# A change to a kernel

A Trainium2 kernel in Tile for eight cores. Each change is traced through the code before it is run; then its result is given, and at the end why.

## The inputs

From the reference program:

~~~python
kernel_name = 'mk_xattn_ffn_d1_seqx_r4_e2babb'
~~~

The reference program's inputs, by name, type and shape, before any split over the cores:

~~~text
x: bfloat16 [8, 512, 256]
ctx_1024: bfloat16 [8, 1601, 256]
L0_xattn_Wq: bfloat16 [256, 256]
L0_xattn_Wk: bfloat16 [256, 256]
L0_xattn_Wv: bfloat16 [256, 256]
L0_xattn_Wo: bfloat16 [256, 256]
L0_ffn_gate_w: bfloat16 [16, 256]
L0_ffn_Wg: bfloat16 [16, 512, 256]
L0_ffn_Wu: bfloat16 [16, 512, 256]
L0_ffn_Wd: bfloat16 [16, 256, 512]
L0_ffn_Ws_g: bfloat16 [512, 256]
L0_ffn_Ws_u: bfloat16 [512, 256]
L0_ffn_Ws_d: bfloat16 [256, 512]
~~~

## The kernel

This version passes the check below.

~~~python
import ml_dtypes
import numpy as np
import concourse.bass as bass
import concourse.tile as tile
from concourse import mybir
BF = mybir.dt.bfloat16
F16 = mybir.dt.float16
F32 = mybir.dt.float32
ALU = mybir.AluOpType
ACTF = mybir.ActivationFunctionType
AX = mybir.AxisListType
L, D, S, H, E, FF = 512, 256, 1601, 16, 16, 512
NS = 13
CAP = 64
CHS = [(0, 256), (256, 128), (384, 128)]
def input_shard_spec():
    ax = ("core_a", "core_b", "hbm")
    return {"x": (ax, None, None), "ctx_1024": (ax, None, None)}
def _consts(nc):
    p = np.arange(128)
    bf = np.zeros((128, 128 + 64 + 128 + 128), np.float32)
    bf[:, 0:128] = np.eye(128)
    bf[:, 128:192] = np.arange(1, 65)[None]
    bf[:, 192:320] = (p[:, None] <= p[None, :])
    bf[:, 320:448] = 1.0
    f = np.zeros((128, 128 + 8 + 32), np.float32)
    f[:, 0:128] = np.eye(128)
    f[:, 128] = np.where((p // 16) % 2 == 1, -1.0, 0.0)
    f[:, 136:168] = np.stack([p < 64, p >= 64], -1)[:, None, None, :].repeat(8, 1).repeat(2, 2).reshape(128, 32)
    return (nc.inline_tensor(bf.astype(ml_dtypes.bfloat16), name="cbf"),
            nc.inline_tensor(f, name="cf32"))
def kernel(tc, ins, outs):
    nc = tc.nc
    x, ctx = ins["x"], ins["ctx_1024"]
    out = outs[0]
    cbf_d, cf_d = _consts(nc)
    from contextlib import ExitStack
    es = ExitStack()
    with es:
        per = es.enter_context(tc.tile_pool(name="per", bufs=1))
        wk = es.enter_context(tc.tile_pool(name="wk", bufs=2))
        att_es = ExitStack()
        att = att_es.enter_context(tc.tile_pool(name="att", bufs=1))
        xr = per.tile([128, 4, D], BF, name="xr")
        nc.scalar.dma_start(out=xr[:], in_=x[0].rearrange("(t p) d -> p t d", p=128))
        cbf = per.tile([128, 448], BF, name="cbf")
        cf = per.tile([128, 168], F32, name="cf")
        mh = per.tile([128, 1], F32, name="mh")
        nc.gpsimd.memset(mh[:], -0.5)
        nc.gpsimd.dma_start(out=cf[:], in_=cf_d[:, :])
        nc.gpsimd.dma_start(out=cbf[:], in_=cbf_d[:, :])
        idb, iota1, tri, onesb = cbf[:, 0:128], cbf[:, 128:192], cbf[:, 192:320], cbf[:, 320:448]
        idf, mq, halfm = cf[:, 0:128], cf[:, 128:129], cf[:, 136:168]
        mhalf = mh[:]
        KC = [(0, 512), (512, 1024), (1024, 1536), (1536, S)]
        ctxT = [att.tile([128, 2, 512 if i < 3 else 80], BF, name=f"ctxT{i}") for i in range(4)]
        WkT = att.tile([128, 2, D], BF, name="WkT")
        WqT = att.tile([128, 2, D], BF, name="WqT")
        WvT = att.tile([128, 2, D], BF, name="WvT")
        gwT = per.tile([128, 2, E], BF, name="gwT")
        WsgT = per.tile([128, 2, FF], BF, name="WsgT")
        WsuT = per.tile([128, 2, FF], BF, name="WsuT")
        WsdT = per.tile([128, 4, D], BF, name="WsdT")
        wo_n = att.tile([128, 2, D], BF, name="wo_n")
        WgT = per.tile([128, 2, E * FF], BF, name="WgT")
        WuT = per.tile([128, 2, E * FF], BF, name="WuT")
        WdT = per.tile([128, 4, E * D], BF, name="WdT")
        tr = nc.sync.dma_start_transpose
        tr(out=WkT[:], in_=ins["L0_xattn_Wk"][:, :])
        nc.scalar.dma_start_transpose(out=WqT[:], in_=ins["L0_xattn_Wq"][:, :])
        tr(out=ctxT[0][:], in_=ctx[0, 0:512, :])
        nc.scalar.dma_start_transpose(out=WvT[:], in_=ins["L0_xattn_Wv"][:, :])
        tr(out=ctxT[1][:], in_=ctx[0, 512:1024, :])
        tr(out=ctxT[2][:], in_=ctx[0, 1024:1536, :])
        tr(out=ctxT[3][:, :, 0:64], in_=ctx[0, 1536:1600, :])
        with nc.allow_non_contiguous_dma(reason="one context row into columns"):
            nc.gpsimd.dma_start(out=ctxT[3][:, :, 64:65],
                                in_=ctx[0, 1600:1601, :].rearrange("o (k p) -> p k o", p=128))
        nc.gpsimd.dma_start(out=wo_n[:], in_=ins["L0_xattn_Wo"].rearrange("(k p) c -> p k c", p=128))
        tr(out=gwT[:], in_=ins["L0_ffn_gate_w"][:, :])
        tr(out=WsgT[:], in_=ins["L0_ffn_Ws_g"][:, :])
        tr(out=WsuT[:], in_=ins["L0_ffn_Ws_u"][:, :])
        tr(out=WsdT[:], in_=ins["L0_ffn_Ws_d"][:, :])
        Wgf = ins["L0_ffn_Wg"].rearrange("e f d -> (e f) d")
        Wuf = ins["L0_ffn_Wu"].rearrange("e f d -> (e f) d")
        Wdf = ins["L0_ffn_Wd"].rearrange("e d f -> (e d) f")
        for i in range(8):
            a, b = i * 2 * FF, (i + 1) * 2 * FF
            tr(out=WgT[:, :, a:b], in_=Wgf[a:b, :])
            tr(out=WuT[:, :, a:b], in_=Wuf[a:b, :])
            a, b = i * 2 * D, (i + 1) * 2 * D
            tr(out=WdT[:, :, a:b], in_=Wdf[a:b, :])
        vt = [att.tile([128, 2, H, 32], BF, name=f"vt{i}") for i in range(7)]
        x1 = [per.tile([128, D], F32, name=f"x1_{i}") for i in range(4)]
        hnb = per.tile([128, 4, D], BF, name="hnb")
        hTh = [per.tile([128, 2, 128], BF, name=f"hTh{i}") for i in range(4)]
        hTl = [att.tile([128, 2, 128], BF, name=f"hTl{i}") for i in range(4)]
        psm = per.tile([128, 4, E], F32, name="psm")
        pTa = att.tile([E, 384], F32, name="pTa")
        pTb = att.tile([E, 128], F32, name="pTb")
        topa = att.tile([E, 64], F32, name="topa")
        topb = att.tile([E, 64], F32, name="topb")
        wrk = [att.tile([E, 384], F32, name=f"wrk{i}") for i in range(2)]
        thr = per.tile([E, 1], F32, name="thr")
        WoTd = per.tile([128, 4, D], BF, name="WoTd")
        wod = att.tile([128, 2, 4, 128], BF, name="wod")
        ones_c = att.tile([128, 1], BF, name="ones_c")
        nc.gpsimd.memset(ones_c[:], 1.0)
        vsum = [att.tile([128, 1], F32, name=f"vsum{g}") for g in range(4)]
        def layernorm_stats(src, nt):
            st = wk.tile([128, nt, 6], F32, name="st", tag="st")
            mv = wk.tile([128, nt, 2], F32, name="mv", tag="mv")
            for t in range(nt):
                nc.vector.bn_stats(out=st[:, t, :], in_=src[:, t, :])
                nc.vector.bn_aggr(out=mv[:, t, :], in_=st[:, t, :])
            ve = wk.tile([128, nt], F32, name="ve", tag="ve")
            rs = wk.tile([128, nt], F32, name="rs", tag="rs")
            nc.vector.tensor_scalar(out=ve[:], in0=mv[:, :, 1], scalar1=1e-5, scalar2=None, op0=ALU.add)
            nc.gpsimd.tensor_tensor(out=rs[:], in0=ve[:], in1=mhalf.to_broadcast([128, nt]), op=ALU.pow)
            return mv, rs
        ET = mybir.EngineType
        ps_a = es.enter_context(tc.tile_pool(name="ps_a", bufs=2, space=bass.MemoryType.PSUM))
        ps_b = es.enter_context(tc.tile_pool(name="ps_b", bufs=1, space=bass.MemoryType.PSUM))
        ps_o = es.enter_context(tc.tile_pool(name="ps_o", bufs=1, space=bass.MemoryType.PSUM))
        ps_p = es.enter_context(tc.tile_pool(name="ps_p", bufs=1, space=bass.MemoryType.PSUM))
        rr = [0]
        def scbank(nm="sc"):
            rr[0] += 1
            if rr[0] % 3 == 0:
                return ps_b.tile([128, 2, 512], F32, name=nm, tag="scb")
            return ps_a.tile([128, 2, 512], F32, name=nm, tag="sca")
        with tc.tile_pool(name="pp", bufs=7) as pp, \
             tc.tile_pool(name="kq", bufs=1) as kq, \
             tc.tile_pool(name="oe", bufs=1) as oe, \
             tc.manual_schedule(engines={ET.PE, ET.Activation, ET.DVE}):
            WkD = [att.tile([128, 2, 4, 2, 16], BF, name=f"WkD{g}") for g in range(4)]
            WqD = [att.tile([128, 2, 4, 2, 16], BF, name=f"WqD{g}") for g in range(4)]
            def dup(dst, srcT, g, eng):
                for k in range(2):
                    v = srcT[:, k, 64 * g:64 * g + 64].rearrange("d (h c) -> d h c", c=16)
                    eng.tensor_copy(out=dst[g][:, k], in_=v.unsqueeze(2).to_broadcast([128, 4, 2, 16]))
            def pbank(big, nm):
                if big:
                    return scbank(nm)[:, 0, :]
                t = ps_p.tile([128, 512], F32, name=nm, tag="pp")
                return t[:, :]
            kts = {}
            qts = {}
            def kproj(g, ci, big=False, act=False):
                n = KC[ci][1] - KC[ci][0]
                ps = pbank(big, "kps")[:, 0:n]
                for k in range(2):
                    nc.tensor.matmul(ps, lhsT=WkD[g][:, k], rhs=ctxT[ci][:, k, 0:n], start=(k == 0), stop=(k == 1))
                kt = kq.tile([128, n], F16, name=f"kt{ci}", tag=f"kt{g}_{ci}")
                if act:
                    nc.scalar.copy(out=kt[:], in_=ps)
                else:
                    nc.vector.tensor_copy(out=kt[:], in_=ps)
                kts[g, ci] = kt
            xnT = [att.tile([128, 2, 2, ln], BF, name=f"xnT{c}") for c, (_, ln) in enumerate(CHS)]
            lnst = {}
            def ln1_s(c):
                a, ln = CHS[c]
                lnst[c] = layernorm_stats(xr[:, a // 128:(a + ln) // 128, :], ln // 128)
            def ln1_t(c, t, act=False):
                a, ln = CHS[c]
                mv, rs = lnst[c]
                xn = wk.tile([128, D], F32, name="xn", tag="xn")
                nc.vector.tensor_scalar(out=xn[:], in0=xr[:, a // 128 + t, :], scalar1=mv[:, t, 0:1],
                                        scalar2=rs[:, t:t + 1], op0=ALU.subtract, op1=ALU.mult)
                tp = pbank(act, "xtp")
                for k in range(2):
                    nc.tensor.transpose(tp[:, 128 * k:128 * k + 128], xn[:, 128 * k:128 * k + 128], idf)
                tv = tp[:, 0:256].rearrange("d (k t) -> d k t", k=2)
                sl = slice(t * 128, (t + 1) * 128)
                if act:
                    nc.scalar.copy(out=xnT[c][:, 0, :, sl], in_=tv)
                else:
                    nc.vector.tensor_copy(out=xnT[c][:, 0, :, sl], in_=tv)
                nc.vector.tensor_sub(out=xnT[c][:, 1, :, sl], in0=tv, in1=xnT[c][:, 0, :, sl])
            def qproj(g, c, big=False):
                n = CHS[c][1]
                ps = pbank(big, "qps")[:, 0:n]
                m = 0
                for k in range(2):
                    for hl in range(2):
                        nc.tensor.matmul(ps, lhsT=WqD[g][:, k], rhs=xnT[c][:, hl, k, :], start=(m == 0), stop=(m == 3))
                        m += 1
                hi = wk.tile([128, 256], F16, name="qhi", tag="qhi")
                nc.vector.tensor_copy(out=hi[:, 0:n], in_=ps)
                qt = kq.tile([128, n], F16, name="qt", tag=f"qt{g}_{c}")
                nc.vector.scalar_tensor_tensor(out=qt[:], in0=hi[:, 0:n], scalar=mq, in1=ps, op0=ALU.mult, op1=ALU.add)
                qts[g, c] = qt
            def vproj(i, big=False, act=False):
                ps = pbank(big, "vps")
                n = 128 if i < 6 else 65
                ng = 2 if i < 6 else 1
                for a in range(ng):
                    s = 2 * i + a
                    for k in range(2):
                        nc.tensor.matmul(ps[0:n, 256 * a:256 * a + 256],
                                         lhsT=ctxT[s // 4][:, k, (s % 4) * 128:(s % 4) * 128 + n], rhs=WvT[:, k, :],
                                         start=(k == 0), stop=(k == 1))
                psv = ps[0:n, 0:256 * ng].rearrange("s (a h c) -> s a h c", a=ng, h=H)
                if act:
                    nc.scalar.copy(out=vt[i][0:n, 0:ng, :, 0:16], in_=psv)
                else:
                    nc.vector.tensor_copy(out=vt[i][0:n, 0:ng, :, 0:16], in_=psv)
                nc.vector.tensor_sub(out=vt[i][0:n, 0:ng, :, 16:32], in0=psv, in1=vt[i][0:n, 0:ng, :, 0:16])
            def vs_item(g):
                ps = pbank(False, "vsps")
                for s in range(NS):
                    m = 128 if s < 12 else 65
                    nc.tensor.matmul(ps[:, 0:1], lhsT=vt[s // 2][0:m, s % 2, 4 * g:4 * g + 4, :], rhs=ones_c[0:m, :],
                                     start=(s == 0), stop=(s == 12))
                nc.vector.tensor_copy(out=vsum[g][:], in_=ps[:, 0:1])
            def prep_wo():
                for k in range(2):
                    src = wo_n[:, k, :].rearrange("o (g h c) -> o g h c", g=4, h=4)
                    dst = wod[:, k, :, :].rearrange("o g (h r c) -> o g h r c", h=4, r=2)
                    for r in range(2):
                        nc.gpsimd.tensor_copy(out=dst[:, :, :, r, :], in_=src)
            def wo_tr(g):
                t = ps_p.tile([128, 1024], BF, name="wotp", tag="pp")
                for k in range(2):
                    nc.tensor.transpose(t[:, 128 * k:128 * k + 128], wod[:, k, g, :], idb)
                nc.vector.tensor_scalar(out=WoTd[:, g, :], in0=t[:, 0:256], scalar1=0.5, scalar2=None, op0=ALU.mult)
            ohl = {}
            pend = []
            def units(c):
                ln = CHS[c][1]
                per_u = 512 // ln
                sl = list(range(NS - 1))
                gr = [sl[i:i + per_u] for i in range(0, NS - 1, per_u)] + [[NS - 1]]
                return [(g, c, ln, sp) for g in range(4) for sp in gr]
            ots = {}
            def issue_av():
                (g, c, ln, sp), pts = pend.pop(0)
                if (g, c) not in ots:
                    ots[g, c] = ps_o.tile([128, 512], F32, name="ot", tag="o")
                ot = ots[g, c]
                for ai, s in enumerate(sp):
                    m = 128 if s < 12 else 65
                    for j in range(4):
                        nc.tensor.matmul(ot[32 * j:32 * j + 32, 0:ln], lhsT=vt[s // 2][0:m, s % 2, 4 * g + j, :],
                                         rhs=pts[j // 2][0:m, j % 2, ai * ln:(ai + 1) * ln],
                                         start=(s == 0), stop=(s == 12), skip_group_check=True)
                if sp[-1] == 12:
                    oh = oe.tile([128, ln], BF, name=f"oh{g}", tag=f"oh{g}{ln}")
                    ol = oe.tile([128, ln], BF, name=f"ol{g}", tag=f"ol{g}{ln}")
                    nc.vector.tensor_scalar(out=oh[:], in0=ot[:, 0:ln], scalar1=vsum[g][:], scalar2=None, op0=ALU.add)
                    nc.vector.scalar_tensor_tensor(out=ol[:], in0=ot[:, 0:ln], scalar=vsum[g][:], in1=oh[:],
                                                   op0=ALU.add, op1=ALU.subtract)
                    ohl[g, c] = (oh, ol)
            def run_unit(u, items, lag):
                g, c, ln, sp = u
                m = 128 if sp[0] < 12 else 65
                ns = len(sp)
                qt = qts[g, c]
                pts = []
                for p2 in range(2):
                    sc = scbank()
                    for ai, s in enumerate(sp):
                        for hh in range(2):
                            j = 2 * p2 + hh
                            nc.tensor.matmul(sc[0:m, hh, ai * ln:(ai + 1) * ln],
                                             lhsT=kts[g, s // 4][32 * j:32 * j + 32, (s % 4) * 128:(s % 4) * 128 + m],
                                             rhs=qt[32 * j:32 * j + 32, :], start=True, stop=True,
                                             tile_position=(32 * j, 0))
                    pt = pp.tile([128, 2, 512], F16, name="pt", tag="pt")
                    nc.scalar.activation(out=pt[0:m, :, 0:ns * ln], in_=sc[0:m, :, 0:ns * ln], func=ACTF.Tanh, scale=0.125)
                    pts.append(pt)
                pend.append((u, pts))
                while len(pend) > lag:
                    issue_av()
                for fn in items:
                    fn()
            def post_a(c, t):
                a = CHS[c][0]
                ps = pbank(False, "x1ps")
                n = 0
                for g in range(4):
                    for src in ohl[g, c]:
                        nc.tensor.matmul(ps[:, 0:D], lhsT=src[:, t * 128:(t + 1) * 128],
                                         rhs=WoTd[:, g, :], start=(n == 0), stop=(n == 7))
                        n += 1
                tt = a // 128 + t
                nc.vector.tensor_add(out=x1[tt][:], in0=ps[:, 0:D], in1=xr[:, tt, :])
            hns = {}
            def post_n(tt):
                st = wk.tile([128, 6], F32, name="st2", tag="st2")
                mv = wk.tile([128, 2], F32, name="mv2", tag="mv2")
                nc.vector.bn_stats(out=st[:], in_=x1[tt][:])
                nc.vector.bn_aggr(out=mv[:], in_=st[:])
                ve = wk.tile([128, 1], F32, name="ve2", tag="ve2")
                rs = wk.tile([128, 1], F32, name="rs2", tag="rs2")
                nc.vector.tensor_scalar(out=ve[:], in0=mv[:, 1:2], scalar1=1e-5, scalar2=None, op0=ALU.add)
                nc.gpsimd.tensor_tensor(out=rs[:], in0=ve[:], in1=mhalf, op=ALU.pow)
                hns[tt] = (mv, rs)
            def post_h(tt):
                mv, rs = hns[tt]
                hn = wk.tile([128, D], F32, name="hn", tag="xn")
                nc.vector.tensor_scalar(out=hn[:], in0=x1[tt][:], scalar1=mv[:, 0:1],
                                        scalar2=rs[:], op0=ALU.subtract, op1=ALU.mult)
                nc.gpsimd.tensor_copy(out=hnb[:, tt, :], in_=hn[:])
                tp = pbank(False, "htp")
                for k in range(2):
                    nc.tensor.transpose(tp[:, 128 * k:128 * k + 128], hn[:, 128 * k:128 * k + 128], idf)
                tv = tp[:, 0:256].rearrange("d (k t) -> d k t", k=2)
                nc.vector.tensor_copy(out=hTh[tt][:], in_=tv)
                nc.vector.tensor_sub(out=hTl[tt][:], in0=tv, in1=hTh[tt][:])
            zs = {}
            def post_c1(tts):
                nt = len(tts)
                lgp = pbank(False, "lg")
                for i, tt in enumerate(tts):
                    n = 0
                    for k in range(2):
                        for src in (hTh[tt], hTl[tt]):
                            nc.tensor.matmul(lgp[:, i * E:(i + 1) * E], lhsT=src[:, k, :], rhs=gwT[:, k, :],
                                             start=(n == 0), stop=(n == 3))
                            n += 1
                lg = lgp[:, 0:nt * E].rearrange("p (t e) -> p t e", t=nt)
                z = wk.tile([128, nt, E], F32, name="z", tag=f"z{nt}")
                mx = wk.tile([128, nt], F32, name="mx", tag=f"mx{nt}")
                nc.vector.reduce_max(out=mx[:], in_=lg, axis=AX.X)
                nc.vector.tensor_sub(out=z[:], in0=lg, in1=mx[:].unsqueeze(2).to_broadcast([128, nt, E]))
                zs[tts[0]] = z
            def post_c2(tts):
                nt = len(tts)
                z = zs[tts[0]]
                sa = wk.tile([128, 2, nt, E], F32, name="sa", tag=f"sa{nt}")
                nc.scalar.activation(out=sa[:, 1], in_=z[:], func=ACTF.Sigmoid, scale=-1.0)
                nc.scalar.activation(out=sa[:, 0], in_=z[:], func=ACTF.Sigmoid)
                ri = wk.tile([128, nt, E], F32, name="ri", tag=f"ri{nt}")
                nc.vector.reciprocal(out=ri[:], in_=sa[:, 1])
                ee = wk.tile([128, nt, E], F32, name="ee", tag=f"ee{nt}")
                nc.vector.tensor_mul(out=ee[:], in0=sa[:, 0], in1=ri[:])
                s8 = wk.tile([128, nt, 16], F32, name="s8", tag=f"s8{nt}")
                nc.vector.tensor_add(out=s8[:, :, 0:8], in0=ee[:, :, 0:8], in1=ee[:, :, 8:16])
                for (o, n, d) in ((0, 4, 8), (8, 2, 12), (12, 1, 14)):
                    v = s8[:, :, o:o + 2 * n].rearrange("p t (n two) -> p t n two", two=2)
                    nc.vector.tensor_add(out=s8[:, :, d:d + n], in0=v[:, :, :, 0], in1=v[:, :, :, 1])
                nc.vector.reciprocal(out=s8[:, :, 15], in_=s8[:, :, 14])
                nc.vector.tensor_mul(out=psm[:, tts[0]:tts[0] + nt, :], in0=ee[:],
                                     in1=s8[:, :, 15:16].to_broadcast([128, nt, E]))
            def post_d(tts, dst, off):
                nt = len(tts)
                pt = pbank(False, "ptp")
                for i, tt in enumerate(tts):
                    nc.tensor.transpose(pt[0:E, 128 * i:128 * i + 128], psm[:, tt, :], idf)
                nc.vector.tensor_copy(out=dst[:, off:off + 128 * nt], in_=pt[0:E, 0:128 * nt])
            cur = {}
            def sort_round(r, src, n, top):
                c_ = src[:, 0:n] if r == 0 else cur["v"]
                nc.vector.max(out=top[:, 8 * r:8 * r + 8], in_=c_)
                if r < 7:
                    nx = wrk[r % 2][:, 0:n]
                    nc.vector.match_replace(out=nx, in_to_replace=top[:, 8 * r:8 * r + 8], in_values=c_, imm_value=-1.0)
                    cur["v"] = nx
            warm = att.tile([128, 512], BF, name="warm")
            nc.vector.memset(warm[:], 0.0)
            wps_ = pbank(True, "wrm")
            for _ in range(12):
                nc.tensor.matmul(wps_, lhsT=warm[:, 0:128], rhs=warm[:], start=True, stop=True)
            ln1_s(0)
            dup(WkD, WkT, 0, nc.vector)
            kproj(0, 0, True, True)
            ln1_t(0, 0, True)
            ln1_t(0, 1, True)
            dup(WqD, WqT, 0, nc.vector)
            vproj(0, True, True)
            kproj(0, 1, True, True)
            qproj(0, 0, True)
            vproj(1, True, True)
            for g in range(1, 4):
                dup(WkD, WkT, g, nc.gpsimd)
                dup(WqD, WqT, g, nc.gpsimd)
            prep_wo()
            P = lambda f, *a: (lambda: f(*a))
            V, K, Q, LS, LT, VS, WO = (lambda i: P(vproj, i)), (lambda g, ci: P(kproj, g, ci)), (lambda g, c: P(qproj, g, c)), \
                (lambda c: P(ln1_s, c)), (lambda c, t: P(ln1_t, c, t)), (lambda g: P(vs_item, g)), (lambda g: P(wo_tr, g))
            SR = lambda r: P(sort_round, r, pTa, 384, topa)
            plan = {
                0: [V(2), K(0, 2)], 1: [V(3)], 2: [V(4), K(0, 3)], 3: [V(5)], 4: [V(6)], 5: [K(1, 0)], 6: [Q(1, 0)],
                7: [VS(0), K(1, 1)], 9: [K(1, 2)], 10: [VS(1)], 11: [K(1, 3)], 12: [K(2, 0)], 13: [Q(2, 0)],
                14: [K(2, 1)], 15: [VS(2)], 16: [K(2, 2)], 17: [VS(3)], 18: [K(2, 3)], 19: [K(3, 0)], 20: [Q(3, 0)],
                21: [K(3, 1), LS(1)], 22: [K(3, 2)], 23: [LT(1, 0)], 24: [K(3, 3)], 25: [Q(0, 1)], 26: [Q(1, 1)],
                27: [WO(0)], 28: [WO(1)], 29: [WO(2)], 30: [Q(2, 1), WO(3)], 31: [Q(3, 1)],
                32: [P(post_a, 0, 0)], 33: [P(post_a, 0, 1), P(post_n, 0), P(post_n, 1)], 35: [P(post_h, 0)], 36: [P(post_h, 1)],
                38: [P(post_c1, (0, 1))], 39: [P(post_c2, (0, 1))], 41: [P(post_d, (0, 1), pTa, 0), LS(2)],
                42: [LT(2, 0)], 43: [Q(0, 2)], 44: [Q(1, 2)], 46: [P(post_a, 1, 0), P(post_n, 2)], 47: [Q(2, 2)],
                48: [P(post_h, 2)], 49: [Q(3, 2)], 50: [P(post_c1, (2,))], 51: [P(post_c2, (2,))],
                53: [P(post_d, (2,), pTa, 256)], 54: [SR(0), SR(1)], 55: [SR(2), SR(3)], 56: [SR(4), SR(5)], 57: [SR(6), SR(7)],
            }
            allu = [u for c in range(3) for u in units(c)]
            for i, u in enumerate(allu):
                run_unit(u, plan.get(i, []), 2 if i < len(allu) - 2 else 1)
            issue_av()
            acc = ps_b.tile([128, 2, 512], F32, name="acc", tag="scb")
            def sgu(t):
                w = ps_a.tile([128, 2, 512], F32, name="sgu", tag="sca")
                for i, wt in enumerate((WsgT, WsuT)):
                    for k in range(2):
                        nc.tensor.matmul(w[:, i, :], lhsT=hTh[t][:, k, :], rhs=wt[:, k, :], start=(k == 0), stop=(k == 1))
                return w
            def smid(w):
                gu = pp.tile([128, 2, 512], BF, name="sgu2", tag="pt")
                hh = pp.tile([128, 512], BF, name="shh", tag="pt")
                nc.scalar.activation(out=gu[:, 0, :], in_=w[:, 0, :], func=ACTF.Gelu)
                nc.scalar.copy(out=gu[:, 1, :], in_=w[:, 1, :])
                nc.gpsimd.tensor_tensor(out=hh[:], in0=gu[:, 1, :], in1=gu[:, 0, :], op=ALU.mult)
                return hh
            def str_(hh):
                hp = ps_o.tile([128, 4, 128], BF, name="shp", tag="o")
                for f in range(4):
                    nc.tensor.transpose(hp[:, f, :], hh[:, 128 * f:128 * f + 128], idb)
                hT = pp.tile([128, 4, 128], BF, name="shT", tag="pt")
                nc.scalar.copy(out=hT[:], in_=hp[:])
                return hT
            def sdn(t, hT):
                for f in range(4):
                    nc.tensor.matmul(acc[:, t // 2, (t % 2) * 256:(t % 2) * 256 + 256], lhsT=hT[:, f, :], rhs=WsdT[:, f, :],
                                     start=(f == 0 and t % 2 == 0), stop=False, skip_group_check=True)
            post_a(2, 0)
            w0 = sgu(0)
            post_n(3)
            post_h(3)
            w1 = sgu(1)
            post_c1((3,))
            post_c2((3,))
            post_d((3,), pTb, 0)
            for r in range(8):
                sort_round(r, pTb, 128, topb)
            h0 = smid(w0)
            h1 = smid(w1)
            t0_ = str_(h0)
            w2 = sgu(2)
            t1_ = str_(h1)
            w3 = sgu(3)
            sdn(0, t0_)
            h2 = smid(w2)
            sdn(1, t1_)
            t2_ = str_(h2)
            h3 = smid(w3)
            sdn(2, t2_)
            t3_ = str_(h3)
            sdn(3, t3_)
            mg = att.tile([E, 64], F32, name="mg")
            nc.vector.tensor_max(out=mg[:], in0=topa[:], in1=topb[:, ::-1])
            nc.vector.tensor_reduce(out=thr[:], in_=mg[:], axis=AX.X, op=ALU.min)
        att_es.close()
        ex = es.enter_context(tc.tile_pool(name="ex", bufs=1))
        ex2 = es.enter_context(tc.tile_pool(name="ex2", bufs=2))
        xtT = ex.tile([128, 2, E * CAP], BF, name="xtT")
        cmbT = [ex.tile([128, L], BF, name=f"cmbT{i}") for i in range(8)]
        wcol = ex.tile([128, 8], F32, name="wcol")
        mine = ex.tile([128, 4 * D], BF, name="mine")
        every = ex.tile([128, 8, 4 * D], BF, name="every")
        oneh = [[ex.tile([128, 8, CAP], BF, name=f"oneh{t}{hf}") for hf in range(2)] for t in range(4)]
        with tc.manual_schedule(engines={ET.PE, ET.Activation, ET.DVE}):
            psp = ex.tile([128, 4, 2, E], BF, name="psp")
            nc.gpsimd.tensor_copy(out=psp[:, :, 0, :], in_=psm[:])
            nc.gpsimd.tensor_sub(out=psp[:, :, 1, :], in0=psm[:], in1=psp[:, :, 0, :])
            thp = ps_p.tile([128, 512], F32, name="thp", tag="pp")
            nc.tensor.transpose(thp[:, 0:E], thr[:].to_broadcast([E, 128]), idf[0:E, 0:E])
            m2 = ex.tile([128, 4, 2, E], BF, name="m2")
            thb = thp[:, 0:E].unsqueeze(1).to_broadcast([128, 4, E])
            nc.vector.tensor_tensor(out=m2[:, :, 0, :], in0=psm[:], in1=thb, op=ALU.is_gt)
            nc.vector.tensor_tensor(out=m2[:, :, 1, :], in0=psm[:], in1=thb, op=ALU.is_equal)
            cps = ps_p.tile([128, 512], F32, name="cps", tag="pp")
            for t in range(4):
                o = cps[:, 32 * t:32 * t + 32]
                for t2 in range(t + 1):
                    nc.tensor.matmul(o, lhsT=(tri if t2 == t else onesb), rhs=m2[:, t2], start=(t2 == 0), stop=(t2 == t))
            for t in range(4):
                nc.tensor.matmul(cps[:, 128:144], lhsT=onesb, rhs=m2[:, t, 0, :], start=(t == 0), stop=(t == 3))
            ng = ex.tile([128, E], F32, name="ng")
            nc.vector.tensor_copy(out=ng[:], in_=cps[:, 128:144])
            cpv = cps[:, 0:128].rearrange("p (t a e) -> p t a e", t=4, a=2)
            s1 = ex.tile([128, 4, E], F32, name="s1")
            s2 = ex.tile([128, 4, E], F32, name="s2")
            slot = ex.tile([128, 4, E], BF, name="slot")
            nc.vector.tensor_add(out=s2[:], in0=cpv[:, :, 1, :], in1=ng[:].unsqueeze(1).to_broadcast([128, 4, E]))
            nc.vector.tensor_mul(out=s1[:], in0=cpv[:, :, 0, :], in1=m2[:, :, 0, :])
            nc.vector.tensor_mul(out=s2[:], in0=s2[:], in1=m2[:, :, 1, :])
            nc.vector.tensor_add(out=slot[:], in0=s1[:], in1=s2[:])
            def dispatch(hf):
                w = ps_a.tile([128, 2, 512], F32, name="xtp", tag="sca")
                for k in range(2):
                    for t in range(4):
                        nc.tensor.matmul(w[:, k, :], lhsT=hnb[:, t, 128 * k:128 * k + 128], rhs=oneh[t][hf][:],
                                         start=(t == 0), stop=(t == 3))
                    nc.scalar.copy(out=xtT[:, k, 512 * hf:512 * hf + 512], in_=w[:, k, :])
            for hf in range(2):
                for t in range(4):
                    nc.vector.tensor_tensor(out=oneh[t][hf][:], in0=iota1.unsqueeze(1).to_broadcast([128, 8, CAP]),
                                            in1=slot[:, t, 8 * hf:8 * hf + 8].unsqueeze(2).to_broadcast([128, 8, CAP]),
                                            op=ALU.is_equal)
            gus, hTs, ews = {}, {}, {}
            def GU(pr):
                w = ps_a.tile([128, 2, 512], F32, name="gu", tag="sca")
                for i, wt in enumerate((WgT, WuT)):
                    for k in range(2):
                        for b in range(2):
                            e = 2 * pr + b
                            nc.tensor.matmul(w[64 * b:64 * b + 64, i, :], lhsT=xtT[:, k, e * CAP:(e + 1) * CAP],
                                             rhs=wt[:, k, e * FF:(e + 1) * FF], start=(k == 0), stop=(k == 1), skip_group_check=True)
                ge = ex2.tile([128, 512], BF, name="ge", tag="ge")
                nc.scalar.activation(out=ge[:], in_=w[:, 0, :], func=ACTF.Gelu)
                hh = ex2.tile([128, 512], BF, name="hh", tag="hh")
                nc.vector.tensor_mul(out=hh[:], in0=w[:, 1, :], in1=ge[:])
                gus[pr] = hh
            def T(pr):
                hp = ps_o.tile([128, 4, 128], BF, name="hp", tag="o")
                for f in range(4):
                    nc.tensor.transpose(hp[:, f, :], gus[pr][:, 128 * f:128 * f + 128], idb)
                hT = ex2.tile([128, 4, 128], BF, name="hT", tag="hT")
                nc.vector.tensor_copy(out=hT[:], in_=hp[:])
                hTs[pr] = hT
            def CT(pr):
                cp = ps_o.tile([128, 4, 128], BF, name="cp", tag="o")
                for t in range(4):
                    nc.tensor.transpose(cp[:, t, :], oneh[t][pr // 4][:, 2 * (pr % 4):2 * (pr % 4) + 2, :], idb)
                nc.scalar.copy(out=cmbT[pr][:], in_=cp[:].rearrange("p a b -> p (a b)"))
            def DN(pr):
                eo = ps_p.tile([128, 512], F32, name="eo", tag="pp")
                for f in range(4):
                    for b in range(2):
                        e = 2 * pr + b
                        nc.tensor.matmul(eo[64 * b:64 * b + 64, 0:D], lhsT=hTs[pr][:, f, 64 * b:64 * b + 64],
                                         rhs=WdT[:, f, e * D:(e + 1) * D], start=(f == 0), stop=(f == 3), skip_group_check=True)
                ew = ex2.tile([128, D], BF, name="ew", tag="ew")
                nc.scalar.activation(out=ew[:], in_=eo[:, 0:D], func=ACTF.Copy, scale=wcol[:, pr:pr + 1])
                ews[pr] = ew
            def CB(pr):
                for t in range(4):
                    nc.tensor.matmul(acc[:, t // 2, (t % 2) * 256:(t % 2) * 256 + 256], lhsT=cmbT[pr][:, t * 128:(t + 1) * 128],
                                     rhs=ews[pr][:], start=False, stop=(pr == 7), skip_group_check=True)
            def WC():
                wps = ps_p.tile([128, 512], F32, name="wps", tag="pp")
                for pr in range(8):
                    for t in range(4):
                        o = 2 * (pr % 4)
                        nc.tensor.matmul(wps[:, 4 * pr:4 * pr + 4], lhsT=oneh[t][pr // 4][:, o:o + 2, :],
                                         rhs=psp[:, t, :, 2 * pr:2 * pr + 2], start=(t == 0), stop=(t == 3))
                wm = ex.tile([128, 8, 4], F32, name="wm")
                nc.vector.tensor_mul(out=wm[:], in0=wps[:, 0:32].rearrange("p (a b) -> p a b", b=4),
                                     in1=halfm.rearrange("p (a b) -> p a b", b=4))
                nc.vector.reduce_sum(out=wcol[:], in_=wm[:], axis=AX.X)
            dispatch(0)
            CT(0)
            GU(0)
            dispatch(1)
            WC()
            GU(1)
            for pr in range(8):
                T(pr)
                if pr < 6:
                    GU(pr + 2)
                DN(pr)
                if pr < 7:
                    CT(pr + 1)
                CB(pr)
            for t in range(4):
                nc.vector.tensor_add(out=mine[:, t * D:(t + 1) * D], in0=acc[:, t // 2, (t % 2) * 256:(t % 2) * 256 + 256], in1=x1[t][:])
        with tc.collective(replica_groups=[list(range(8))], shared_outs=[every[:]], sems=1) as cc:
            (recv,) = cc.sems
            cc.remote_dma_broadcast_einops(every[:], mine[:], remote_sem=recv, repeat="R p f -> S p R f")
            cc.wait_inc(recv, 16, acquire=[every[:]])
        ov = out.rearrange("b (t p) d -> p b t d", p=128)
        for r in range(8):
            (nc.sync if r % 2 == 0 else nc.scalar).dma_start(
                out=ov[:, r, :, :], in_=every[:, r, :].rearrange("p (t d) -> p t d", t=4))
~~~

## The check

Each version is built for the chip and then run in the instruction-level simulator with its race detector on. The run must end, and the outputs must be finite and agree with the reference within bounds. A version can fail by a data race, a semaphore race, a deadlock, NaN or inf, wrong values, a read of memory that it has not written, or a refusal by the build. The simulator fills memory that was never written with NaN and refuses most reads of bytes that still belong to an earlier tile. Tile gives a tile its slot at its first write; tiles of one tag take their slots in the order in which the code first writes them, while other ready work may be reordered; a deadlock over slots is found when the kernel is built.

## Change 1, to the kernel above

~~~diff
--- before.py
+++ after.py
@@ -42,13 +42,20 @@
         att_es = ExitStack()
         att = att_es.enter_context(tc.tile_pool(name="att", bufs=1))
         xr = per.tile([128, 4, D], BF, name="xr")
-        nc.scalar.dma_start(out=xr[:], in_=x[0].rearrange("(t p) d -> p t d", p=128))
+        xv = x[0].rearrange("(t p) d -> p t d", p=128)
+        nc.scalar.dma_start(out=xr[:, 0:2, :], in_=xv[:, 0:2, :])
+        nc.scalar.dma_start(out=xr[:, 2:4, :], in_=xv[:, 2:4, :])
         cbf = per.tile([128, 448], BF, name="cbf")
         cf = per.tile([128, 168], F32, name="cf")
         mh = per.tile([128, 1], F32, name="mh")
+        wn = {}
+        nc.gpsimd.dma_start(out=cbf[:], in_=cbf_d[:, :])
+        for nm in ("Wk", "Wq", "Wv"):
+            wn[nm] = att.tile([128, 2, D], BF, name=f"{nm}n")
+            nc.gpsimd.dma_start(out=wn[nm][:], in_=ins[f"L0_xattn_{nm}"].rearrange("(m p) d -> p m d", p=128))
+            if nm == "Wk":
+                nc.gpsimd.dma_start(out=cf[:], in_=cf_d[:, :])
         nc.gpsimd.memset(mh[:], -0.5)
-        nc.gpsimd.dma_start(out=cf[:], in_=cf_d[:, :])
-        nc.gpsimd.dma_start(out=cbf[:], in_=cbf_d[:, :])
         idb, iota1, tri, onesb = cbf[:, 0:128], cbf[:, 128:192], cbf[:, 192:320], cbf[:, 320:448]
         idf, mq, halfm = cf[:, 0:128], cf[:, 128:129], cf[:, 136:168]
         mhalf = mh[:]
@@ -66,10 +73,7 @@
         WuT = per.tile([128, 2, E * FF], BF, name="WuT")
         WdT = per.tile([128, 4, E * D], BF, name="WdT")
         tr = nc.sync.dma_start_transpose
-        tr(out=WkT[:], in_=ins["L0_xattn_Wk"][:, :])
-        nc.scalar.dma_start_transpose(out=WqT[:], in_=ins["L0_xattn_Wq"][:, :])
         tr(out=ctxT[0][:], in_=ctx[0, 0:512, :])
-        nc.scalar.dma_start_transpose(out=WvT[:], in_=ins["L0_xattn_Wv"][:, :])
         tr(out=ctxT[1][:], in_=ctx[0, 512:1024, :])
         tr(out=ctxT[2][:], in_=ctx[0, 1024:1536, :])
         tr(out=ctxT[3][:, :, 0:64], in_=ctx[0, 1536:1600, :])
@@ -132,7 +136,7 @@
         with tc.tile_pool(name="pp", bufs=7) as pp, \
              tc.tile_pool(name="kq", bufs=1) as kq, \
              tc.tile_pool(name="oe", bufs=1) as oe, \
-             tc.manual_schedule(engines={ET.PE, ET.Activation, ET.DVE}):
+             tc.manual_schedule(engines={ET.PE, ET.Activation, ET.DVE, ET.Pool}):
             WkD = [att.tile([128, 2, 4, 2, 16], BF, name=f"WkD{g}") for g in range(4)]
             WqD = [att.tile([128, 2, 4, 2, 16], BF, name=f"WqD{g}") for g in range(4)]
             def dup(dst, srcT, g, eng):
@@ -231,7 +235,7 @@
                 ln = CHS[c][1]
                 per_u = 512 // ln
                 sl = list(range(NS - 1))
-                gr = [sl[i:i + per_u] for i in range(0, NS - 1, per_u)] + [[NS - 1]]
+                gr = [sl[i:i + per_u] for i in range(0, NS - 1, per_u)]
                 return [(g, c, ln, sp) for g in range(4) for sp in gr]
             ots = {}
             def issue_av():
@@ -239,13 +243,12 @@
                 if (g, c) not in ots:
                     ots[g, c] = ps_o.tile([128, 512], F32, name="ot", tag="o")
                 ot = ots[g, c]
-                for ai, s in enumerate(sp):
+                for s, hp in pts:
                     m = 128 if s < 12 else 65
                     for j in range(4):
                         nc.tensor.matmul(ot[32 * j:32 * j + 32, 0:ln], lhsT=vt[s // 2][0:m, s % 2, 4 * g + j, :],
-                                         rhs=pts[j // 2][0:m, j % 2, ai * ln:(ai + 1) * ln],
-                                         start=(s == 0), stop=(s == 12), skip_group_check=True)
-                if sp[-1] == 12:
+                                         rhs=hp[j], start=(s == 0), stop=(s == 12), skip_group_check=True)
+                if sp[-1] == 11:
                     oh = oe.tile([128, ln], BF, name=f"oh{g}", tag=f"oh{g}{ln}")
                     ol = oe.tile([128, ln], BF, name=f"ol{g}", tag=f"ol{g}{ln}")
                     nc.vector.tensor_scalar(out=oh[:], in0=ot[:, 0:ln], scalar1=vsum[g][:], scalar2=None, op0=ALU.add)
@@ -254,22 +257,30 @@
                     ohl[g, c] = (oh, ol)
             def run_unit(u, items, lag):
                 g, c, ln, sp = u
-                m = 128 if sp[0] < 12 else 65
-                ns = len(sp)
                 qt = qts[g, c]
-                pts = []
+                sets = [sp] + ([[12]] if sp[-1] == 11 else [])
+                byh = {}
                 for p2 in range(2):
-                    sc = scbank()
-                    for ai, s in enumerate(sp):
-                        for hh in range(2):
-                            j = 2 * p2 + hh
-                            nc.tensor.matmul(sc[0:m, hh, ai * ln:(ai + 1) * ln],
-                                             lhsT=kts[g, s // 4][32 * j:32 * j + 32, (s % 4) * 128:(s % 4) * 128 + m],
-                                             rhs=qt[32 * j:32 * j + 32, :], start=True, stop=True,
-                                             tile_position=(32 * j, 0))
-                    pt = pp.tile([128, 2, 512], F16, name="pt", tag="pt")
-                    nc.scalar.activation(out=pt[0:m, :, 0:ns * ln], in_=sc[0:m, :, 0:ns * ln], func=ACTF.Tanh, scale=0.125)
-                    pts.append(pt)
+                    for ss in sets:
+                        m = 128 if ss[0] < 12 else 65
+                        ns = len(ss)
+                        sc = scbank()
+                        for ai, s in enumerate(ss):
+                            for hh in range(2):
+                                j = 2 * p2 + hh
+                                nc.tensor.matmul(sc[0:m, hh, ai * ln:(ai + 1) * ln],
+                                                 lhsT=kts[g, s // 4][32 * j:32 * j + 32, (s % 4) * 128:(s % 4) * 128 + m],
+                                                 rhs=qt[32 * j:32 * j + 32, :], start=True, stop=True,
+                                                 tile_position=(32 * j, 0))
+                        if m == 128:
+                            pt = pp.tile([128, 2, 512], F16, name="pt", tag="pt")
+                        else:
+                            pt = oe.tile([128, 2, ln], F16, name="ptt", tag=f"ptt{p2}{ln}")
+                        nc.scalar.activation(out=pt[0:m, :, 0:ns * ln], in_=sc[0:m, :, 0:ns * ln], func=ACTF.Tanh, scale=0.125)
+                        for ai, s in enumerate(ss):
+                            for hh in range(2):
+                                byh[s, 2 * p2 + hh] = pt[0:m, hh, ai * ln:(ai + 1) * ln]
+                pts = [(s, [byh[s, j] for j in range(4)]) for ss in sets for s in ss]
                 pend.append((u, pts))
                 while len(pend) > lag:
                     issue_av()
@@ -358,20 +369,35 @@
                     nx = wrk[r % 2][:, 0:n]
                     nc.vector.match_replace(out=nx, in_to_replace=top[:, 8 * r:8 * r + 8], in_values=c_, imm_value=-1.0)
                     cur["v"] = nx
+            def wtrans(nm, dst, dd):
+                tp = ps_a.tile([128, 2, 1024], BF, name="wtp", tag="sca") if rr[0] % 3 != 2 else ps_b.tile([128, 2, 1024], BF, name="wtp", tag="scb")
+                rr[0] += 1
+                tv = tp[:, 0, 0:512].rearrange("d (k c) -> d k c", k=2)
+                for k in range(2):
+                    for m in range(2):
+                        nc.tensor.transpose(tv[:, k, 128 * m:128 * m + 128], wn[nm][:, m, 128 * k:128 * k + 128], idb)
+                if dd is not None:
+                    for k in range(2):
+                        nc.vector.tensor_copy(out=dd[0][:, k], in_=tv[:, k, 0:64].rearrange("d (h c) -> d h c", c=16)
+                                              .unsqueeze(2).to_broadcast([128, 4, 2, 16]))
+                nc.scalar.copy(out=dst[:], in_=tv)
             warm = att.tile([128, 512], BF, name="warm")
             nc.vector.memset(warm[:], 0.0)
             wps_ = pbank(True, "wrm")
-            for _ in range(12):
+            for _ in range(6):
                 nc.tensor.matmul(wps_, lhsT=warm[:, 0:128], rhs=warm[:], start=True, stop=True)
             ln1_s(0)
-            dup(WkD, WkT, 0, nc.vector)
-            kproj(0, 0, True, True)
+            wtrans("Wk", WkT, WkD)
             ln1_t(0, 0, True)
             ln1_t(0, 1, True)
-            dup(WqD, WqT, 0, nc.vector)
+            wtrans("Wq", WqT, WqD)
+            kproj(0, 0, True, True)
+            qproj(0, 0, True)
+            wtrans("Wv", WvT, None)
+            kproj(0, 1, True, True)
             vproj(0, True, True)
-            kproj(0, 1, True, True)
-            qproj(0, 0, True)
+            kproj(0, 2, True, True)
+            kproj(0, 3, True, True)
             vproj(1, True, True)
             for g in range(1, 4):
                 dup(WkD, WkT, g, nc.gpsimd)
@@ -382,16 +408,15 @@
                 (lambda c: P(ln1_s, c)), (lambda c, t: P(ln1_t, c, t)), (lambda g: P(vs_item, g)), (lambda g: P(wo_tr, g))
             SR = lambda r: P(sort_round, r, pTa, 384, topa)
             plan = {
-                0: [V(2), K(0, 2)], 1: [V(3)], 2: [V(4), K(0, 3)], 3: [V(5)], 4: [V(6)], 5: [K(1, 0)], 6: [Q(1, 0)],
-                7: [VS(0), K(1, 1)], 9: [K(1, 2)], 10: [VS(1)], 11: [K(1, 3)], 12: [K(2, 0)], 13: [Q(2, 0)],
-                14: [K(2, 1)], 15: [VS(2)], 16: [K(2, 2)], 17: [VS(3)], 18: [K(2, 3)], 19: [K(3, 0)], 20: [Q(3, 0)],
-                21: [K(3, 1), LS(1)], 22: [K(3, 2)], 23: [LT(1, 0)], 24: [K(3, 3)], 25: [Q(0, 1)], 26: [Q(1, 1)],
-                27: [WO(0)], 28: [WO(1)], 29: [WO(2)], 30: [Q(2, 1), WO(3)], 31: [Q(3, 1)],
-                32: [P(post_a, 0, 0)], 33: [P(post_a, 0, 1), P(post_n, 0), P(post_n, 1)], 35: [P(post_h, 0)], 36: [P(post_h, 1)],
-                38: [P(post_c1, (0, 1))], 39: [P(post_c2, (0, 1))], 41: [P(post_d, (0, 1), pTa, 0), LS(2)],
-                42: [LT(2, 0)], 43: [Q(0, 2)], 44: [Q(1, 2)], 46: [P(post_a, 1, 0), P(post_n, 2)], 47: [Q(2, 2)],
-                48: [P(post_h, 2)], 49: [Q(3, 2)], 50: [P(post_c1, (2,))], 51: [P(post_c2, (2,))],
-                53: [P(post_d, (2,), pTa, 256)], 54: [SR(0), SR(1)], 55: [SR(2), SR(3)], 56: [SR(4), SR(5)], 57: [SR(6), SR(7)],
+                0: [V(2)], 1: [V(3)], 2: [V(4)], 3: [V(5)], 4: [V(6), Q(1, 0)], 5: [K(1, 0), VS(0)],
+                6: [K(1, 1)], 7: [K(1, 2)], 8: [VS(1)], 9: [K(1, 3)], 10: [Q(2, 0)], 11: [K(2, 0)],
+                12: [K(2, 1), WO(0)], 13: [VS(2)], 14: [K(2, 2), WO(1)], 15: [K(2, 3)], 16: [Q(3, 0)], 17: [K(3, 0)],
+                18: [K(3, 1), WO(2)], 19: [VS(3)], 20: [K(3, 2), WO(3)], 21: [K(3, 3), LS(1)], 22: [LT(1, 0)], 23: [Q(0, 1)],
+                24: [Q(1, 1)], 25: [Q(2, 1)], 26: [P(post_a, 0, 0)], 27: [P(post_a, 0, 1), P(post_n, 0), P(post_n, 1)],
+                28: [Q(3, 1), LS(2)], 29: [P(post_h, 0)], 30: [P(post_h, 1)], 31: [LT(2, 0)], 32: [P(post_c1, (0, 1))],
+                33: [P(post_c2, (0, 1)), Q(0, 2)], 34: [Q(1, 2)], 35: [P(post_d, (0, 1), pTa, 0), Q(2, 2)],
+                36: [Q(3, 2)], 37: [P(post_a, 1, 0), P(post_n, 2)], 39: [P(post_h, 2)], 41: [P(post_c1, (2,))], 42: [P(post_c2, (2,))],
+                43: [P(post_d, (2,), pTa, 256)], 44: [SR(0), SR(1)], 45: [SR(2), SR(3)], 46: [SR(4), SR(5)], 47: [SR(6), SR(7)],
             }
             allu = [u for c in range(3) for u in units(c)]
             for i, u in enumerate(allu):
@@ -458,7 +483,7 @@
         mine = ex.tile([128, 4 * D], BF, name="mine")
         every = ex.tile([128, 8, 4 * D], BF, name="every")
         oneh = [[ex.tile([128, 8, CAP], BF, name=f"oneh{t}{hf}") for hf in range(2)] for t in range(4)]
-        with tc.manual_schedule(engines={ET.PE, ET.Activation, ET.DVE}):
+        with tc.manual_schedule(engines={ET.PE, ET.Activation, ET.DVE, ET.Pool}):
             psp = ex.tile([128, 4, 2, E], BF, name="psp")
             nc.gpsimd.tensor_copy(out=psp[:, :, 0, :], in_=psm[:])
             nc.gpsimd.tensor_sub(out=psp[:, :, 1, :], in0=psm[:], in1=psp[:, :, 0, :])
~~~

### Trace

1. The diff in order.
   - `xr` is loaded by two DMAs (t 0:2, 2:4) from scalar.
   - `cbf`, three new `att` tiles `wn["Wk"/"Wq"/"Wv"]` ([128,2,256] BF, 1024 B each) and `cf` load on gpsimd. The `mh` memset comes after them.
   - The transposing DMAs into WkT, WqT, WvT go.
   - `ET.Pool` joins both manual schedules.
   - `units` no longer emits [12] alone. `run_unit` appends set [12] to the unit ending at 11, with new tags `ptt{p2}{ln}` in `oe` (bufs 1). `issue_av` walks `(s, hp)` pairs and closes at 11.
   - New `wtrans` uses tags sca/scb and writes WkT/WqT/WvT plus WkD[0]/WqD[0].
   - The warm loop is 6, the prologue is reordered, and `plan` is rewritten for 48 units.

2. Weights: does `wtrans` write the layout the removed DMAs wrote? `wn[p,m,d] = W[128m+p, d]`. The transpose of `wn[nm][:, m, 128k:128k+128]` into `tv[:, k, 128m:128m+128]` gives `tv[d,k,o] = W[o,128k+d]`. This is the layout that pairs with `ctxT`, whose last column is filled by `"o (k p) -> p k o"`. The group-0 copies take `tv[:, k, 0:64]` with the same unsqueeze as `dup`. Groups 1 to 3 read `WkT`/`WqT` in `dup` after `nc.scalar.copy(out=dst[:], in_=tv)`, and `vproj(0)` follows `wtrans("Wv")`. Every reader has a writer.

3. Legality of those operands. Transposes are BF in and BF out, each a unit-step run of 128 starting on a 4-byte boundary; the Trainium skill's PSUM page says such a 2-byte transpose lands each element at its own address. Four share bank 0 of the tile and accumulate nothing. DVE and ACT read BF from PSUM, which is permitted, and write SBUF. Both read the same bank, which would collide if simultaneous, but Tile serializes two engines on a bank within a tensor. `idb` comes from the `cbf` DMA, a tracked dependency.

4. Bank rotation. `wtrans` takes scb when `rr[0] % 3 == 2` before its increment, the same test as `scbank` after it. By hand: wrm rr=1 sca; Wk rr=2 sca; two ln1_t rr=3 scb and 4 sca; Wq 5 sca; kproj 6 scb; qproj 7 sca; Wv 8 sca; kproj 9 scb; vproj 10 sca; kproj 11 sca, 12 scb; vproj 13 sca. [128,2,1024] BF is 4096 B, the tag's size. All readers of each tile are written before the next holder of its slot, so no cycle arises.

5. Unit count: c=0 has 6 per group, units 0–23; c=1 has 3 per group, 24–35; c=2 has 36–47. With lag 2, the AV of unit i is issued in unit i+2 before that unit's items.
   - vt: AV of unit 2 runs in unit 4, V(2) is at 0. AV of unit 5 (s 10, 11, 12) runs in unit 7, V(5) at 3 and V(6) at 4.
   - vsum: closings of c=0 fall in units 7, 13, 19, 25; VS items are at 5, 8, 13, and 19. VS(2) at 13 precedes 19, VS(3) at 19 precedes 25.

6. K and Q, each read before any item of its own unit. Group 0: all four K and Q(0,0) are in the prologue. Unit 6: Q(1,0) at 4, K(1,0) at 5; unit 8 K(1,1) at 6; unit 10 K(1,2) at 7; unit 11 also needs K(1,3), at 9. Unit 12: 10 and 11; unit 14: 12; unit 16: 14; unit 17 needs K(2,3), at 15. Unit 18: 16 and 17; unit 20: 18; unit 22: 20; unit 23 needs K(3,3), at 21. For c=1, units 24, 27, 30, 33 need Q at 23, 24, 25, 28, after LS(1) 21 and LT(1,0) 22. For c=2, units 36, 39, 42, 45 need Q at 33, 34, 35, 36, after LS(2) 28 and LT(2,0) 31. No lookup comes early.

7. The tail chain. `post_a(0,0)` at 26 needs `ohl[3,0]`, made in unit 25; WO items are at 12, 14, 18, 20. `post_a(1,0)` at 37 needs `ohl[3,1]`: unit 35's AV is issued in unit 37 before its items. `post_d` at 35 and 43 fills pTa columns 0:256 and 256:384; SR begins at 44. SR(7) at 47 precedes the pTb rounds, so `cur` is not mixed.

8. Slots of reused tags. `pt`: at most 3 units pending times 2 tiles is 6 of 7. `ptt`, bufs 1: could the next writer wait on an unissued AV? With ln=128 the next closing unit is i+3, and the AV of i is issued in i+2; the change from c=1 to c=2 (35 to 38) is also 3. `oh{g}128` of c=2 is first written in unit 40, while `post_a(1,0)` read c=1's in 37. `mv2`/`rs2` third use is at 37, after post_h at 29. No deadlock.

9. AV accumulation: the pairs run s = 0..11 then 12, so `start=(s == 0)` and `stop=(s == 12)` still bracket each group; `hp[j]` has 65 partitions exactly when lhsT has. The `ptt` activation writes [0:65] and only those are read. Score matmuls keep one row tile per bank within a tile: j = 2*p2+hh, bank hh.

10. Pool in program order: pow of ln1_s(0), six dups, prep_wo, pow of LS(1), post_n and post_h work with the pow of LS(2) among it, smid. Each waits only on work written earlier on other engines or on loads; `mh` is set before the block. No Pool operand is in PSUM. The second block's two psp instructions read psm, already complete. No cycle.

11. SBUF space, per partition, each tile rounded to 32 B. per: 118,688. wk: 3,040 × 2 = 6,080. att: 44,256 + 3,072 = 47,328. pp: 14,336. kq: 12,928 + 4,096 = 17,024. oe: 6,144 + 3,072 = 9,216. The total is 212,672 B. The SBUF page gives about 208 KiB usable, so a few hundred bytes at most remain. It fits by the printed lines, though any small builder reservation would eat into that. The later `ex` stage, after `att` closes, needs less.

12. Loads: the two xr DMAs cover t = 0..3 disjointly. Transposing DMAs now issue from sync alone, so the skill's hazard of two transposing streams loses its second stream.

13. Weighing: the riskiest new accesses are the `ptt` slots, closed by `while len(pend) > lag` issuing AV one unit before reuse, and the SBUF total, which fits only narrowly. No failing line was found; the forecast is a pass, with the build's space check as the residual risk.

Verdict before the run: it passes the check (chance of passing: 83 in 100).

### Result

The version passed the check.

## Why change 1 passed

A near version read memory that it had not written, or went out of bounds:

~~~text
concourse.bass_interp.WorkerFailure: Worker process crashed during simulation: 1 (exit code 1), 2 (exit code 1), 3 (exit code 1), 4 (exit code 1), 5 (exit code 1), 6 (exit code 1), 7 (exit code 1), 8 (exit code 1)
Worker 1 raised RuntimeError: Attempt to read data for sbuf tensor ctxT3_121 (id: 16) accessed memory that's partially uninitialized
(The other workers' errors are in this exception's `raised`, and on stderr.)
~~~

From that version to this one:

~~~diff
--- before.py
+++ after.py
@@ -78,4 +78,8 @@
         tr(out=ctxT[2][:], in_=ctx[0, 1024:1536, :])
         tr(out=ctxT[3][:, :, 0:64], in_=ctx[0, 1536:1600, :])
+        with nc.allow_non_contiguous_dma(reason="one context row into columns"):
+            nc.gpsimd.dma_start(out=ctxT[3][:, :, 64:65],
+                                in_=ctx[0, 1600:1601, :].rearrange("o (k p) -> p k o", p=128))
+        nc.gpsimd.dma_start(out=wo_n[:], in_=ins["L0_xattn_Wo"].rearrange("(k p) c -> p k c", p=128))
         tr(out=gwT[:], in_=ins["L0_ffn_gate_w"][:, :])
         tr(out=WsgT[:], in_=ins["L0_ffn_Ws_g"][:, :])
@@ -399,8 +403,4 @@
                 dup(WkD, WkT, g, nc.gpsimd)
                 dup(WqD, WqT, g, nc.gpsimd)
-            with nc.allow_non_contiguous_dma(reason="one context row into columns"):
-                nc.gpsimd.dma_start(out=ctxT[3][:, :, 64:65],
-                                    in_=ctx[0, 1600:1601, :].rearrange("o (k p) -> p k o", p=128))
-            nc.gpsimd.dma_start(out=wo_n[:], in_=ins["L0_xattn_Wo"].rearrange("(k p) c -> p k c", p=128))
             prep_wo()
             P = lambda f, *a: (lambda: f(*a))
~~~

The weak spot is the 65th column of `ctxT[3]`, which holds the last context row. `kproj(0, 3, True, True)` now stands in the prologue; before the change `K(0, 3)` was an item of unit 2. Its width is `KC[3]`, 1601 − 1536 = 65, so its matmuls read `ctxT[ci][:, k, 0:n]` with n = 65. The transposing load fills only `ctxT[3][:, :, 0:64]`. Column 64 comes from the one gpsimd DMA to `ctxT[3][:, :, 64:65]`.

Here that DMA is written beside the other loads, before the manual schedule, so Tile records the matmul as a reader of a written column and makes it wait. The near version writes the DMA after the `dup` loop, behind `kproj(0, 3, True, True)`. A dependency runs from an earlier write to a later read, so that read had no writer for column 64. The message says `ctxT3_121` is "partially uninitialized", which fits 64 of 65 columns written. It names no instruction; `kproj(0, 3)` is likely, because the other readers of that column (`V(6)`, `K(1, 3)` and later) are written after the DMA in both versions.

The rule is Tile's tracking of accesses in the order in which the code writes them, and the message agrees with it. `wo_n` moved too, but in both versions it stands before `prep_wo()`, its reader.

On a chip. No chip run of this version is shown, and a pass in the simulator leaves that open.

The trace in hindsight. The forecast was right. The recounted bank rotation, unit plan and SBUF sum (212,672 B of about 208 KiB) all stand.

Steps 5 to 8 decide the new plan, but the riskiest read was passed over. Step 2 mentions the last `ctxT` column only for its layout, and step 6 checks "all four K and Q(0,0) are in the prologue" as lookups, without asking who writes column 64 before `kproj(0, 3)`. Step 13 named the `ptt` slots and space instead.

The result settles step 11's doubt about space: the build accepted the kernel.

To carry over. When a projection moves ahead into a prologue, check every column it reads, including a remainder filled by a separate DMA, for a write that stands earlier in program order.
